# A change to a kernel

A Trainium2 kernel in raw Bass. Each change is traced through the code before it is run; then its result is given, and at the end why.

## The inputs

The reference program's inputs, by name, type and shape:

~~~text
x: float32 [2, 256, 256]
fside_BxSxS_0: float32 [2, 256, 256]
ctx_1024: float32 [2, 4096, 256]
L0_xattn_Wq: float32 [256, 256]
L0_xattn_bq: float32 [256]
L0_xattn_Wk: float32 [256, 256]
L0_xattn_bk: float32 [256]
L0_xattn_Wv: float32 [256, 256]
L0_xattn_bv: float32 [256]
L0_xattn_Wp: float32 [256, 256]
L0_xattn_bp: float32 [256]
L0_attn_q_w: float32 [256, 256]
L0_attn_q_b: float32 [256]
L0_attn_k_w: float32 [256, 256]
L0_attn_k_b: float32 [256]
L0_attn_v_w: float32 [256, 256]
L0_attn_v_b: float32 [256]
L0_attn_o_w: float32 [256, 256]
L0_attn_o_b: float32 [256]
L0_ffn_w1s: float32 [256, 1024]
L0_ffn_w2s: float32 [256, 1024]
L0_ffn_w3s: float32 [1024, 256]
L0_ffn_W1: float32 [8, 256, 1024]
L0_ffn_W2: float32 [8, 256, 1024]
L0_ffn_W3: float32 [8, 1024, 256]
L0_ffn_Wg: float32 [256, 8]
L1_xattn_w_q: float32 [256, 256]
L1_xattn_b_q: float32 [256]
L1_xattn_w_k: float32 [256, 256]
L1_xattn_b_k: float32 [256]
L1_xattn_w_v: float32 [256, 256]
L1_xattn_b_v: float32 [256]
L1_xattn_w_o: float32 [256, 256]
L1_xattn_b_o: float32 [256]
L1_attn_Wqkv: float32 [768, 256]
L1_attn_bqkv: float32 [768]
L1_attn_Wout: float32 [256, 256]
L1_attn_bout: float32 [256]
L1_attn_Wimp: float32 [1, 256]
L1_attn_bimp: float32 [1]
L1_attn_Walpha: float32 [16, 256]
L1_attn_balpha: float32 [16]
L1_attn_spike_threshold: float32 []
L1_attn_log_k: float32 [16]
L1_attn_qk_scale: float32 []
L1_ffn_W_r: float32 [256, 256]
L1_ffn_W_k: float32 [256, 256]
L1_ffn_W_v: float32 [256, 256]
L1_ffn_mu_r: float32 [256]
L1_ffn_mu_k: float32 [256]
L2_xattn_Wq: float32 [256, 256]
L2_xattn_bq: float32 [256]
L2_xattn_Aq: float32 [16, 256]
L2_xattn_Bq: float32 [256, 16]
L2_xattn_Wf: float32 [512, 256]
L2_xattn_bf: float32 [512]
L2_xattn_Af: float32 [16, 256]
L2_xattn_Bf: float32 [512, 16]
L2_xattn_Wp: float32 [256, 256]
L2_xattn_bp: float32 [256]
L2_xattn_Ap: float32 [16, 256]
L2_xattn_Bp: float32 [256, 16]
L2_attn_W_in: float32 [256, 1024]
L2_attn_conv_w: float32 [512, 1, 4]
L2_attn_conv_b: float32 [512]
L2_attn_W_x: float32 [512, 33]
L2_attn_W_dt: float32 [512, 1]
L2_attn_b_dt: float32 [512]
L2_attn_A_log: float32 [16]
L2_attn_D: float32 [512]
L2_attn_W_out: float32 [512, 256]
L2_ffn_Wg: float32 [256, 8]
L2_ffn_W1: float32 [8, 256, 1024]
L2_ffn_b1: float32 [8, 1024]
L2_ffn_W2: float32 [8, 1024, 256]
L2_ffn_b2: float32 [8, 256]
L3_xattn_q_w: float32 [256, 256]
L3_xattn_k_w: float32 [256, 256]
L3_xattn_norm_w: float32 [256]
L3_xattn_gate_w: float32 [256, 256]
L3_xattn_gate_b: float32 [256]
L3_attn_Wq: float32 [256, 512]
L3_attn_Wk: float32 [256, 512]
L3_attn_Wv: float32 [256, 512]
L3_attn_Wo: float32 [512, 256]
L3_ffn_Wq: float32 [256, 256]
L3_ffn_Wk_c: float32 [256, 64]
L3_ffn_Wv_c: float32 [256, 64]
L3_ffn_Wk: float32 [64, 256]
L3_ffn_Wv: float32 [64, 256]
L3_ffn_Wo: float32 [256, 256]
L3_ffn_W_shared_in: float32 [256, 1024]
L3_ffn_W_shared_out: float32 [512, 256]
L3_ffn_W1_shared: float32 [256, 1024]
L3_ffn_W2_experts: float32 [8, 512, 256]
L3_ffn_Wg_gate: float32 [256, 2]
L3_ffn_We_gate: float32 [256, 8]
L3_ffn_group_bias: float32 [2]
L3_ffn_expert_bias: float32 [8]
L3_ffn_norm1_w: float32 [256]
L3_ffn_norm2_w: float32 [256]
~~~

## The kernel

This version passes the check below. Parts that the changes do not touch are left out, as marked.

~~~python
from contextlib import ExitStack, contextmanager
import concourse.bass as bass
import numpy as np
from concourse import mybir
F32 = mybir.dt.float32
ACT = mybir.ActivationFunctionType
ALU = mybir.AluOpType
AX = mybir.AxisListType
P = 128
B = 2
T = 256
C = 256
H = 16
KC = C // P
NT = B * T // P
NTOK = B * T
TB = T // P
S = 4096
ST = S // P
E = 8
# ... lines 21 to 28 left out
def stage(nc, *names):
# ... lines 30 to 48 left out
class Steps:
    def __init__(self, engine, done):
        self.engine, self.done, self.n = engine, done, 0
    def __call__(self, instruction):
        self.n += 1
        instruction.then_inc(self.done, 1)
        self.engine.wait_ge(self.done, self.n)
# ... lines 56 to 58 left out
    def sb(self, name, shape, dt=F32):
# ... lines 60 to 65 left out
    def sb(self, name, shape, dt=F32):
        return self.es.enter_context(self.nc.sbuf_tensor(f"{self.prefix}_{name}", shape, dt))
    def ps(self, name, shape, dt=F32):
# ... lines 69 to 77 left out
        def _(sp):
            for dst, src in pairs[0::2]:
                sp.dma_start(dst, src).then_inc(loaded_sp, 16)
            if late:
                late[0].start(sp, late[1])
            sp.wait_ge(loaded_sp, 16 * len(pairs[0::2]))
        @block.scalar
        def _(act):
            for dst, src in pairs[1::2]:
                act.dma_start(dst, src).then_inc(loaded_act, 16)
            if pairs[1::2]:
                act.wait_ge(loaded_act, 16 * len(pairs[1::2]))
        @block.vector
        def _(dve):
            for n, one in enumerate(vector):
                one().then_inc(dve_done, 1)
                dve.wait_ge(dve_done, n + 1)
        @block.gpsimd
        def _(gp):
            for n, one in enumerate(pool_engine):
                one().then_inc(pool_done, 1)
                gp.wait_ge(pool_done, n + 1)
def load_ahead(sp, pairs, loaded):
    for dst, src in pairs:
        sp.dma_start(dst, src).then_inc(loaded, 16)
    if pairs:
        sp.wait_ge(loaded, 16 * len(pairs))
def normalize(nc, K, X, xn, xnT, eps, rms=False, w=None, fill=True, begin=(), late=(), await_loads=False, pool_engine=(), cast=None):
    with pool(nc, f"nrm{nc.next_id()}") as p:
# ... lines 107 to 114 left out
        with stage(nc, "dve_step", "var_ready", "sd_ready", "rows_ready", "turned", "stored", "pool_step") as \
                (block, dve_step, var_ready, sd_ready, rows_ready, turned, stored, pool_step):
            @block.sync
            def _(sp):
                K["weight_loads"].start(sp, begin)
                K["sp_loads"].start(sp, late)
                if await_loads:
                    K["weight_loads"].wait(sp)
            @block.gpsimd
            def _(gp):
                step = Steps(gp, pool_step)
                for one in pool_engine:
                    step(one())
                if cast:
                    K["weight_loads"].wait(gp)
                    step(cast())
            @block.vector
            def _(dve):
                step = Steps(dve, dve_step)
                for t in range(NT):
                    nc.vector.bn_stats(stats[:, t, :], X[:, t, :]).then_inc(dve_step, 1)
                step.n = NT
                dve.wait_ge(dve_step, step.n)
                for t in range(NT):
                    nc.vector.bn_aggr(mv[:, t, :], stats[:, t, :]).then_inc(dve_step, 1)
                step.n += NT
                dve.wait_ge(dve_step, step.n)
# ... lines 142 to 148 left out
                step(nc.vector.reciprocal(rstd[:], sd[:]))
                for t in range(NT):
# ... lines 151 to 153 left out
                    else:
                        nc.vector.tensor_scalar(xn[:, t, :], X[:, t, :], mv[:, t, 0:1], rstd[:, t:t + 1],
                                                ALU.subtract, ALU.mult).then_inc(rows_ready, 1)
# ... lines 157 to 160 left out
            def _(act):
                act.wait_ge(var_ready, 1)
                nc.scalar.activation(sd[:], var[:], ACT.Sqrt).then_inc(sd_ready, 1)
                if xnT is not None:
                    act.wait_ge(turned, 1)
                    nc.scalar.copy(xnT[:, 1, :], psT[:, 1, :]).then_inc(stored, 1)
            @block.tensor
            def _(pe):
                if xnT is None:
                    return
                for _ in range(10 if fill else 0):
                    nc.tensor.matmul(psI[:], K["ident16"], K["mask16_q"], start=True, stop=True)
                for t in range(NT):
                    pe.wait_ge(rows_ready, t + 1)
                    for k in range(KC):
                        last = nc.tensor.transpose(psT[:, k, t * P:(t + 1) * P], xn[:, t, k * P:(k + 1) * P], K["ident"])
# ... lines 177 to 188 stand in the diff
            @block.sync
            def _(sp):
                K["weight_loads"].start(sp, begin)
                load_ahead(sp, loads, loaded)
                if await_loads:
                    await_loads.wait(sp)
            @block.tensor
            def _(pe):
                for n, (_, _, terms, _, _) in enumerate(jobs):
                    if n >= ring:
                        pe.wait_ge(took[jobs[n - ring][4]], turn[n - ring] + 1)
                    for i, term in enumerate(terms):
                        if term[0] == "turn":
                            _, rows, at = term
                            last = nc.tensor.transpose(view(n)[:, at:at + rows.shape[0]], rows, K["ident"])
                        elif len(term) > 2:
                            lhsT, rhs, at, first, final = term
                            last = nc.tensor.matmul(view(n)[:, at:at + rhs.shape[1]], lhsT, rhs, start=first, stop=final)
                        else:
                            last = nc.tensor.matmul(view(n), *term, start=i == 0, stop=i == len(terms) - 1)
                    last.then_inc(product_ready, 1)
            @block.vector
            def _(dve):
                step = Steps(dve, dve_step)
                for one in vector:
                    step(one())
                for n, job in enumerate(jobs):
# ... lines 216 to 221 stand in the diff
                for one in scalar:
                    step(one())
                for n, job in enumerate(jobs):
# ... lines 225 to 230 stand in the diff
    return lambda ps, step: nc.scalar.copy(dst, ps)
def vadd(nc, dst, other):
    return lambda ps, step: nc.vector.tensor_tensor(dst, ps, other, ALU.add)
def vbias(nc, dst, bias):
    return lambda ps, step: nc.vector.tensor_scalar(dst, ps, bias, None, ALU.add)
def sbias(nc, dst, bias):
    return lambda ps, step: nc.scalar.activation(dst, ps, ACT.Identity, bias=bias)
def project_T(W, n_out, xT, evac, engine, cols=NTOK, kc=KC):
    return [(P, cols, [(W[:, k, m * P:(m + 1) * P], xT[:, k, 0:cols]) for k in range(kc)], evac(m), engine)
            for m in range(n_out // P)]
def project_rows(W, n_out, xT, evac, engine, bias=None, tiles=NT, kc=KC, ones=None):
    extra = [(ones, bias)] if bias is not None else []
    return [(P, n_out, [(xT[:, k, t * P:(t + 1) * P], W[:, k, 0:n_out]) for k in range(kc)] + extra, evac(t), engine)
            for t in range(tiles)]
# ... lines 245 to 251 left out
def store_parts(nc, K, jobs, SLOTS=6, loads=(), kept=(), follow=(), vector=()):
    made = [n for n, job in enumerate(jobs) if isinstance(job[2], list)]
    with pool(nc, f"prt{nc.next_id()}") as p:
# ... lines 255 to 259 left out
        def source(n):
            m, w, terms = jobs[n][0:3]
            return banks[0:m, made.index(n) % RING, 0:w] if n in made else terms
        with stage(nc, "product_ready", "first_ready", "rest_ready", "second_ready", "third_ready", "loaded",
                   "kept_ready", "kept_added", "dve_step", *[f"stored{i}" for i in range(SLOTS)]) as \
                (block, product_ready, first_ready, rest_ready, second_ready, third_ready, loaded, kept_ready, kept_added, dve_step, *stored):
            @block.tensor
            def _(pe):
                for r, n in enumerate(made):
                    m, w, terms, _, _ = jobs[n]
                    if r >= RING:
                        pe.wait_ge(rest_ready, made[r - RING] + 1)
                    for i, term in enumerate(terms):
                        last = nc.tensor.matmul(banks[0:m, r % RING, 0:w], *term, start=i == 0, stop=i == len(terms) - 1)
                    last.then_inc(product_ready, 1)
                for n, (terms, _, _) in enumerate(kept):
                    if n >= 2:
                        pe.wait_ge(kept_added, n - 1)
                    for i, term in enumerate(terms):
# ... lines 279 to 281 left out
            def _(act):
# ... lines 283 to 286 left out
                for n, (m, w, _, bias, _) in enumerate(jobs):
                    if n in made:
                        act.wait_ge(product_ready, made.index(n) + 1)
# ... lines 290 to 294 left out
                    else:
                        nc.scalar.activation(dst, src, ACT.Identity, bias=bias).then_inc(first_ready, 1)
# ... lines 297 to 300 left out
            def _(dve):
# ... lines 302 to 304 left out
                def third(n):
                    m, w = jobs[n][0:2]
                    dve.wait_ge(second_ready, n + 1)
                    nc.vector.tensor_tensor(parts[0:m, n % SLOTS, 2, 0:w], left[0:m, n % 2, 0:w], parts[0:m, n % SLOTS, 1, 0:w],
                                            ALU.subtract).then_inc(third_ready, 1)
                for n, (m, w, _, bias, _) in enumerate(jobs):
# ... lines 311 to 314 left out
                    if bias is None:
                        nc.vector.tensor_tensor(dst, src, first, ALU.subtract).then_inc(rest_ready, 1)
                    else:
                        nc.vector.scalar_tensor_tensor(out=dst, in0=src, scalar=bias, in1=first, op0=ALU.add, op1=ALU.subtract).then_inc(rest_ready, 1)
# ... lines 319 to 327 left out
            def _(sp):
                for dst, src in loads:
                    sp.dma_start(dst, src).then_inc(loaded, 16)
                for n, (m, w, _, _, dst) in enumerate(jobs):
                    sp.wait_ge(third_ready, n + 1)
                    sp.dma_start(dst, parts[0:m, n % SLOTS, :, 0:w]).then_inc(stored[n % SLOTS], 16)
                for i in range(min(SLOTS, len(jobs))):
                    sp.wait_ge(stored[i], 16 * len(range(i, len(jobs), SLOTS)))
                if loads:
                    sp.wait_ge(loaded, 16 * len(loads))
            @block.gpsimd
            def _(gp):
                for count, pairs in follow:
                    for i in range(min(SLOTS, count)):
                        gp.wait_ge(stored[i], 16 * len(range(i, count, SLOTS)))
                    K["pool_loads"].start(gp, pairs)
                K["pool_loads"].wait(gp)
# ... lines 345 to 379 left out
def long_attention(nc, K, items, outs, scale, key_loads, value_loads, blocks=(), blocks_before=None, lead=4):
    N, n = len(items), items[0].units
    G = N * n
# ... lines 383 to 392 left out
    with pool(nc, f"sta{nc.next_id()}") as p:
# ... lines 394 to 410 left out
        with stage(nc, "pool_step", "max_product", "score_ready", "max_taken", "max_ready", "max_split", "max_turned", "shifted", "probs_ready",
# ... lines 412 to 455 left out
            def _(pe):
# ... lines 457 to 494 left out
                def turn(h):
# ... lines 496 to 498 left out
                    if h:
                        pe.wait_ge(shifted, h)
# ... lines 501 to 509 left out
                for h in range(N):
                    for i, pair in enumerate(pairs):
                        units = [h * n + s for s in pair]
                        if i == 0:
                            pe.wait_ge(shifted, h + 1)
# ... lines 515 to 534 left out
            def _(dve):
                def take(u):
                    dve.wait_ge(max_product, u + 1)
                    view, into = items[u // n].maxima(u % n)[1]
                    nc.vector.tensor_reduce(into(parts[:, u // n % 2]), view(psA[:, u % 2, :]), AX.X, ALU.max).then_inc(max_taken, 1)
                    if (u + 1) % n == 0:
# ... lines 541 to 544 left out
                        nc.vector.tensor_reduce(neg[:, h % 2, :], parts[:, h % 2], AX.X, ALU.max, negate=True).then_inc(max_ready, 1)
                def shift(h):
                    dve.wait_ge(max_turned, h + 1)
                    nc.vector.tensor_copy(items[h].q[SHIFT:SHIFT + 3, :], psM[SHIFT:SHIFT + 3, 0:COLS * P]).then_inc(shifted, 1)
                def invert(g):
                    dve.wait_ge(sums_read, g + 1)
                    nc.vector.reciprocal(den[:, g % NR, :], den[:, g % NR, :]).then_inc(inverted, 1)
# ... lines 552 to 568 left out
            def _(act):
# ... lines 570 to 582 left out
                def exponential(u):
                    if u >= NP:
                        act.wait_ge(probs_used, u - NP + 1)
                    for i in range(halves[u % n]):
                        at = half_at(u) + i
                        act.wait_ge(score_ready, at + 1)
                        nc.scalar.activation(probs[:, u % NP, i * 512:(i + 1) * 512], psS[:, at % 2, :], ACT.Exp, scale=scale).then_inc(probs_ready, 1)
# ... lines 590 to 603 left out
            def _(gp):
# ... lines 605 to 608 left out
                def split_block(m):
# ... lines 610 to 616 left out
                    nc.gpsimd.tensor_tensor(third, left[:], second, ALU.subtract).then_inc(block_split, 1)
# ... lines 618 to 631 left out
def short_attention(nc, K, q, k, v, attT, scale, mask, HP, next_loads=()):
    spare = HP == 32
    N, QUADS, LEAD, NP = B * H // 2, B * H // 4, 3, 4
# ... lines 635 to 637 left out
    W = 3 * P if mask else 2 * T
# ... lines 639 to 664 left out
            def _(sp):
                load_ahead(sp, next_loads, next_loaded)
# ... lines 667 to 859 left out
class Weights:
# ... lines 861 to 865 left out
        self.loads = [(self.tile[:, a:b], arrays[name][:, a:b]) for a, b in zip(cut, cut[1:]) if b > a]
# ... lines 867 to 869 left out
    def __getitem__(self, key):
        at, shape = self.specs[key]
# ... lines 872 to 876 left out
def add_to_residual(nc, K, X, W, attT, kc, bias, begin=()):
    gemms(nc, K, project_rows(W, C, attT, lambda t: vadd(nc, X[:, t, :], X[:, t, :]), "v",
                           bias=bias, kc=kc, ones=K["ones"][0:1, :]), begin=begin)
def heads_T(nc, W, bias, xT, dst, kc=KC, extra=None):
# ... lines 881 to 903 left out
    return [(P, P * min(4, tiles), [("turn", rows[:, t0 + t, k * P:(k + 1) * P], t * P) for t in range(min(4, tiles))],
             evac(k, t0), engine) for t0 in range(0, tiles, 4) for k in range(width // P)]
def project_context(nc, K, w, q_jobs, cxT, keys_at, scrv, clears, early, follow):
# ... lines 907 to 910 left out
    with pool(nc, f"prj{nc.next_id()}") as p:
# ... lines 912 to 916 left out
        with stage(nc, "padded", "key_product", "value_product", "first_ready", "rest_ready", "second_ready", "third_ready",
# ... lines 918 to 920 left out
            def bias(n):
# ... lines 922 to 966 left out
            def _(act):
                def second(n):
                    act.wait_ge(rest_ready, n + 1)
                    nc.scalar.copy(parts[:, n % KSLOTS, 1, :], left[:, n % 2, :]).then_inc(second_ready, 1)
                for n in range(NK):
                    act.wait_ge(key_product, n + 1)
                    if n >= KSLOTS:
                        act.wait_ge(keys_stored[n % KSLOTS], 16 * (n // KSLOTS))
                    nc.scalar.activation(parts[:, n % KSLOTS, 0, :], psK[:, n % KRING, :], ACT.Identity, bias=bias(n)).then_inc(first_ready, 1)
                    if n:
                        second(n - 1)
                second(NK - 1)
# ... lines 979 to 1042 left out
        V = [p.sb("V0", [P, ST, P])]
# ... lines 1044 to 1135 left out
def channel_mix(nc, K, X, arrays, specs, own, ahead):
    with pool(nc, "l1f") as p:
# ... lines 1138 to 1151 left out
            def _(dve):
                step = Steps(dve, dve_step)
                step(nc.vector.memset(prev[:].rearrange("p k (b t) -> p k b t", b=B)[:, :, :, 0], 0.0))
                for k in range(KC):
                    step(nc.vector.tensor_copy(prev[:, k, :].rearrange("p (b t) -> p b t", b=B)[:, :, 1:T],
                                               xnT[:, k, :].rearrange("p (b t) -> p b t", b=B)[:, :, 0:T - 1]))
                step(nc.vector.tensor_scalar(om[:], w["mu"], -1.0, 1.0, ALU.mult, ALU.add))
                for dst, at in ((xr, 0), (xk, KC)):
                    for k in range(KC):
                        step(nc.vector.tensor_scalar(dst[:, k, :], prev[:, k, :], om[:, at + k:at + k + 1], None, ALU.mult))
                        step(nc.vector.scalar_tensor_tensor(out=dst[:, k, :], in0=xnT[:, k, :], scalar=w["mu"][:, at + k:at + k + 1],
                                                            in1=dst[:, k, :], op0=ALU.mult, op1=ALU.add))
# ... lines 1164 to 1170 left out
        def gate(t):
# ... lines 1172 to 1180 left out
        self.loads = self.w.loads + [(self.shared[:, i, :], arrays["W"][E * P:, i * KC * FF:(i + 1) * KC * FF]) for i in range(3)]
# ... lines 1182 to 1186 left out
        self.loads = self.w.loads + list(zip((x[:] for x in self.first), self.sources(0)))
    def sources(self, e):
        return [self.arrays[n][bass.ds(e, 1)].rearrange("o (k p) n -> p (o k) n", p=P) for n in ("M1", "M2")]
def routed_geglu(nc, K, X, arrays, specs, own, ahead):
    SLOTS = NT + E - 1
    RING = 3
    with pool(nc, "l0f") as p:
# ... lines 1194 to 1229 left out
        with pool(nc, "exp") as p2:
# ... lines 1231 to 1235 left out
            with stage(nc, "dve_step", "cleared", "chosen_ready", "counts_ready", "spots_ready", "spread", "spread_copied", "index_ready",
# ... lines 1237 to 1241 left out
                loaded = K["expert_loads"]
                @block.gpsimd
                def _(gp):
                    nc.gpsimd.memset(zero[:], 0.0).then_inc(cleared, 1)
                    gp.wait_ge(index_ready, 1)
                    for s in range(SLOTS):
                        if s >= RING:
                            gp.wait_ge(rows_ready, s - RING + 1)
                        gp.indirect_dma_start(fetched[s % RING][:].rearrange("p i n -> p (i n)"), None, arrays["W"],
                                              bass.IndirectOffsetOnAxis(index[:, s:s + 1], 0)).then_inc(loaded[s % RING], 16)
                    for i in range(RING):
                        gp.wait_ge(loaded[i], 16 * len(range(i, SLOTS, RING)))
# ... lines 1254 to 1441 left out
def hyperbolic_attention(nc, K, X, arrays, specs, own, ahead):
    NQ = 2 * H
    NAMES = ("qE", "kE", "qH", "kH")
    with pool(nc, "l1a") as p:
        w = K["ahead"]["L1_attn"]
        gates = p.sb("gates", [P, NT, H + 1])
# ... lines 1448 to 1452 left out
        with pool(nc, "l1b") as p1:
# ... lines 1454 to 1468 left out
            ones = K["ones"][0:1, :]
# ... lines 1470 to 1479 left out
            def flat(x):
                return x[:].rearrange("p t h -> p (t h)")
# ... lines 1482 to 1488 left out
                def _(gp):
                    gp.wait_ge(om_ready, 1)
                    nc.gpsimd.tensor_tensor(heads("qE")[:, :, :, 0:16], qk[:, :, of["q"], :], over(om[:], 16), ALU.mult).then_inc(plain_ready, 1)
                    gp.wait_ge(plain_ready, 1)
                @block.scalar
                def _(act):
                    nc.scalar.activation(sq[:], qk[:], ACT.Square).then_inc(squares_ready, 1)
                    act.wait_ge(sums_ready, 1)
                    nc.scalar.activation(norm[:], norm[:], ACT.Sqrt).then_inc(norms_ready, 1)
                    nc.scalar.copy(heads("kE")[:, :, :, 0:16], qk[:, :, of["k"], :])
                    act.wait_ge(times_in, 1)
                    for n in ("q", "k"):
                        nc.scalar.activation(heads(n + "H")[:, :, :, 0], time[:, :, of[n]], ACT.Sqrt, bias=K["ones"][:, 0:1]).then_inc(times_ready, 1)
                    act.wait_ge(times_ready, 2)
# ... lines 1503 to 1542 left out
def hyperbolic_softmax(nc, K, turned, coef, spikes, v, attT, ahead):
    PAIRS, QUADS, W, SLOTS = B * H // 2, B * H // 4, 3 * P, 3
# ... lines 1545 to 1553 left out
    with pool(nc, "hyp") as p:
# ... lines 1555 to 1570 left out
        with stage(nc, "spikes_spread", "spikes_copied", "hyper_ready", "reach_ready", "root_in", "root_ready", "sum_ready", "log_ready", "square_ready",
# ... lines 1572 to 1577 left out
            def _(sp):
                load_ahead(sp, ahead, ahead_loaded)
            @block.tensor
            def _(pe):
# ... lines 1582 to 1599 left out
                def turn(k):
# ... lines 1601 to 1604 left out
                            last = nc.tensor.transpose(pair("turn", k)[:, j, i * P:(i + 1) * P], D[:, 2 * k + j, i * P:(i + 1) * P], K["ident"])
# ... lines 1606 to 1688 left out
            def _(gp):
                for b in range(B):
                    for k in range(b * HALF, (b + 1) * HALF):
                        gp.wait_ge(root_ready, k + 1)
                        nc.gpsimd.tensor_tensor(line(D, k), line(D, k), line(R, k), ALU.add).then_inc(sum_ready, 1)
                    for k in range(b * HALF, (b + 1) * HALF):
                        gp.wait_ge(log_ready, k + 1)
                        nc.gpsimd.tensor_tensor(line(R, k), line(D, k), line(D, k), ALU.mult).then_inc(square_ready, 1)
# ... lines 1697 to 1737 left out
def pooled_attention(nc, K, X, arrays, specs, own, ahead):
    NKT = TB + ST
    with pool(nc, "l3x") as p:
# ... lines 1741 to 1750 left out
        with pool(nc, "l3y") as p1:
# ... lines 1752 to 1756 left out
            gemms(nc, K, project_T(w["q"], C, znT, lambda m: vcopy(nc, q1[:, m, :]), "v")
                  + project_rows(w["gate"], C, xnT, lambda t: (lambda ps, step: nc.scalar.activation(alpha[:, t, :], ps, ACT.Sigmoid)), "s",
                                 bias=w["gate_b"], ones=K["ones"][0:1, :]))
            gemms(nc, K, project_T(w["k"], C, q1, lambda m: vcopy(nc, q2[:, m, :]), "v"), await_loads=K["sp_loads"])
        pooled_softmax(nc, K, X, xn, q2, alpha, zn, znT, cx, cxT, context_loads(1), turned_context(arrays, cxT, 1, "ctxQ"), NKT, K["begin"]["L3_attn"])
def pooled_softmax(nc, K, X, xn, q2, alpha, zn, znT, cx, cxT, next_loads, turned_loads, NKT, begin):
# ... lines 1763 to 1772 left out
    def by_dve(kind, u):
        return u == SU if kind == "score" else u % 2 == 1
    def taken(n, dve):
        return sum(1 for kind, _, u in order[:n + 1] if by_dve(kind, u) == dve)
    with pool(nc, "l3z") as p:
# ... lines 1778 to 1785 left out
        with stage(nc, "next_loaded", "turned_loaded", "unit_ready", "dve_took", "act_took", "top_step", "top_ready", "exp_ready", "h_ready",
# ... lines 1787 to 1789 left out
            def _(sp):
                for dst, src in next_loads:
                    sp.dma_start(dst, src).then_inc(next_loaded, 16)
                sp.wait_ge(unit_ready, place["score", TB - 1, SU] + 1)
                for dst, src in turned_loads:
                    sp.dma_start(dst, src).then_inc(turned_loaded, 16)
                K["weight_loads"].start(sp, begin)
                sp.wait_ge(next_loaded, 16 * len(next_loads))
                sp.wait_ge(turned_loaded, 16 * len(turned_loads))
# ... lines 1799 to 1856 left out
            def _(dve):
                tops_done = Steps(dve, top_step)
                blend = Steps(dve, blend_step)
                for n, (kind, i, u) in enumerate(order):
                    dst = destination(kind, i, u)
                    if by_dve(kind, u):
                        dve.wait_ge(unit_ready, n + 1)
                        if kind == "score":
                            nc.vector.tensor_tensor(sc[:, i % 2, S:S + T], banks[:, n % RING, 0:T], K["mask_q"][:, i % TB, :], ALU.add).then_inc(dve_took, 1)
                            dve.wait_ge(dve_took, taken(n, True))
                        else:
                            nc.vector.tensor_copy(dst, banks[:, n % RING, 0:dst.shape[-1]]).then_inc(dve_took, 1)
                    if kind == "score":
                        src = dst if u < SU else sc[:, i % 2, S:S + T]
                        if u < SU:
                            dve.wait_ge(act_took, taken(n, False))
                        tops_done(nc.vector.tensor_reduce(tops[:, i % 2, u:u + 1], src, AX.X, ALU.max))
                        if u == SU:
                            if i >= 2:
                                dve.wait_ge(exp_ready, i - 1)
                            tops_done(nc.vector.tensor_reduce(top[:, i % 2:i % 2 + 1], tops[:, i % 2, :], AX.X, ALU.max, negate=True))
                            nc.vector.tensor_scalar(top[:, i % 2:i % 2 + 1], top[:, i % 2:i % 2 + 1], 1.0 / 16.0, None, ALU.mult).then_inc(top_ready, 1)
                    if kind == "probs" and u == PU - 1:
                        dve.wait_ge(h_ready, i + 1)
                        dve.wait_ge(exp_ready, i + 1)
# ... lines 1882 to 1888 left out
def state_space(nc, K, X, arrays, specs, own, ahead):
# ... lines 1890 to 1892 left out
    with pool(nc, "l2s") as p:
# ... lines 1894 to 1922 left out
        with stage(nc, "act_done") as (block, act_done):
            @block.scalar
            def _(act):
                for m in range(CH):
                    nc.scalar.activation(xs[:, m, :], conv[:, m, :], ACT.Silu).then_inc(act_done, 1)
                act.wait_ge(act_done, CH)
# ... lines 1929 to 1936 left out
        with pool(nc, "l2r") as p2:
            psB = p2.ps("psB", [P, AHEAD, 512])
            with stage(nc, "act_step", "soft_ready", "dve_step", "spread", "rows_copied") as (block, act_step, soft_ready, dve_step, spread, rows_copied):
                @block.tensor
                def _(pe):
                    for s in range(AHEAD):
                        spread_row(psB[:, s, :], 1 + s).then_inc(spread, 1)
                @block.scalar
                def _(act):
                    step = Steps(act, act_step)
                    step(nc.scalar.activation(delta[:], raw[:], ACT.Abs))
                    step(nc.scalar.activation(delta[:], delta[:], ACT.Exp, scale=-1.0))
                    nc.scalar.activation(delta[:], delta[:], ACT.Ln, bias=K["ones"][:, 0:1]).then_inc(soft_ready, 1)
                @block.vector
                def _(dve):
                    step = Steps(dve, dve_step)
                    for s in range(AHEAD):
                        dve.wait_ge(spread, s + 1)
                        nc.vector.tensor_copy(rowsB[:, s, :], psB[:, s, :]).then_inc(rows_copied, 1)
                    dve.wait_ge(act_step, 1)
                    step(nc.vector.tensor_scalar(raw[:], raw[:], 0.0, None, ALU.max))
                    dve.wait_ge(soft_ready, 1)
                    step(nc.vector.tensor_tensor(delta[:], delta[:], raw[:], ALU.add))
                    step(nc.vector.tensor_tensor(dx[:], delta[:], xs[:], ALU.mult))
                    dve.wait_ge(rows_copied, AHEAD)
        with pool(nc, "l2t") as p2:
# ... lines 1963 to 1969 left out
            N = NS * CH
            with stage(nc, "input_spread", "input_copied", "reader_spread", "skip_ready", "starts_cleared", "input_ready", "decay_ready", "states_ready",
# ... lines 1972 to 1977 left out
                def _(sp):
                    load_ahead(sp, ahead, ahead_loaded)
# ... lines 1980 to 2002 left out
                def _(act):
                    act.wait_ge(starts_cleared, 1)
                    for i in range(N):
# ... lines 2006 to 2008 left out
                        nc.scalar.activation(after_first(decay[:, i % 2, :]), after_first(delta[:, m, :]), ACT.Exp, scale=A[:, s:s + 1]).then_inc(decay_ready, 1)
# ... lines 2010 to 2018 left out
                def _(gp):
                    for i in range(N):
                        s, m = i // CH, i % CH
                        if s >= AHEAD:
                            gp.wait_ge(input_copied, s - AHEAD + 1)
                        if i >= 3:
                            gp.wait_ge(states_ready, i - 2)
                        nc.gpsimd.tensor_tensor(u[:, i % 3, :], rowsB[:, s % ROWS, :], dx[:, m, :], ALU.mult).then_inc(input_ready, 1)
                @block.vector
                def _(dve):
# ... lines 2029 to 2054 left out
                    for m in range(CH):
                        dve.wait_ge(summed, N - CH + m + 1)
                        nc.vector.tensor_tensor(yT[:, m, :], psY[:, m, :], z[:, m, :], ALU.mult).then_inc(dve_step, 1)
                    dve.wait_ge(dve_step, CH)
        gemms(nc, K, project_rows(w["out"], C, yT, lambda t: vadd(nc, X[:, t, :], X[:, t, :]), "v", kc=CH))
def expert_choice(nc, K, X, arrays, specs, own, ahead):
    RING = 3
    with pool(nc, "l2f") as p:
# ... lines 2063 to 2072 left out
        rank = p.sb("rank", [P, E, NT])
# ... lines 2074 to 2084 left out
        with pool(nc, "l2e") as p2:
# ... lines 2086 to 2091 left out
            with stage(nc, "spread", "spread_copied", "counted", "ranked", "placed", "scaled_ready", "gathered", "gathered_copied", "turned", "turned_copied",
# ... lines 2093 to 2096 left out
                def _(sp):
                    for e in range(1, E):
                        if e >= RING:
                            sp.wait_ge(rows_ready, e - RING + 1)
                        for dst, src in zip((W1[e % RING][:], W2[e % RING][:]), sources(e)):
                            sp.dma_start(dst, src).then_inc(loaded[e % RING], 16)
                    for i in range(RING):
                        sp.wait_ge(loaded[i], 32 * len(range(i or RING, E, RING)))
                @block.tensor
                def _(pe):
# ... lines 2107 to 2124 left out
                    def inner(e):
                        pe.wait_ge(gathered_copied, e + 1)
                        if e:
                            pe.wait_ge(loaded[e % RING], 32 * len(range(e % RING or RING, e + 1, RING)))
# ... lines 2129 to 2133 left out
                    def outer(e):
# ... lines 2135 to 2137 left out
                        nc.tensor.matmul(psR[:, 0:C], K["ones"][0:1, :], w["b2"][0:1, e * C:(e + 1) * C], start=False, stop=True).then_inc(rows_ready, 1)
# ... lines 2139 to 2165 left out
                def _(gp):
                    nc.gpsimd.memset(zero[:], 0.0).then_inc(cleared, 1)
                @block.scalar
                def _(act):
# ... lines 2170 to 2182 left out
                    for e in range(E):
                        for f in range(FC):
                            act.wait_ge(inner_ready, 2 * e + f // 4 + 1)
                            nc.scalar.activation(hT[:, f, :], psH[:, f // 4, f % 4, :], ACT.Gelu, bias=w["b1"][:, e * FC + f:e * FC + f + 1]).then_inc(gelu_ready, 1)
# ... lines 2187 to 2191 left out
                def _(dve):
                    def count(e):
# ... lines 2194 to 2196 left out
                        for t in range(NT):
                            nc.vector.tensor_scalar(junk[:, 2 * t, :], scores[:, e % 2, :], score[:, e, t:t + 1], 0.0, ALU.is_gt, ALU.add,
                                                    accum_out=over[:, e, t:t + 1]).then_inc(counted, 1)
                            nc.vector.scalar_tensor_tensor(out=junk[:, 2 * t + 1, :], in0=scores[:, e % 2, :], scalar=score[:, e, t:t + 1], in1=w["before"][:, t, :],
                                                           op0=ALU.is_equal, op1=ALU.mult, accum_out=same[:, e, t:t + 1]).then_inc(counted, 1)
                        dve.wait_ge(counted, 2 * NT * (e + 1))
                        nc.vector.tensor_tensor(rank[:, e, :], over[:, e, :], same[:, e, :], ALU.add).then_inc(ranked, 1)
# ... lines 2204 to 2238 left out
def rope_and_groups(nc, K, X, arrays, specs, own, ahead):
    HID = 512
    HC = HID // P
    with pool(nc, "l3f") as p:
        w = own or Weights(nc, p, "L3_ffn", arrays, specs)
        we = Weights(nc, p, "L3_ffn_experts", arrays, specs, now=False)
# ... lines 2245 to 2247 left out
        x1T = p.sb("x1T", [P, KC, NTOK])
        with pool(nc, "l3g") as p1:
# ... lines 2250 to 2260 left out
            gemms(nc, K, [(64, NTOK, [(w[n][:, k, :], xnT[:, k, :]) for k in range(KC)], vcopy(nc, dst[:, 0, :]), "v")
# ... lines 2262 to 2271 left out
            gemms(nc, K, project_T(w["q"], C, xnT, straight(qT), "v") + project_T(w["k"], C, lowk, straight(kT), "v", kc=1)
                  + project_T(w["qx"], C, xnT, crossed(qT, 0), "v") + project_T(w["kx"], C, lowk, crossed(kT, KC), "v", kc=1))
            def spread(src, dst, bias):
                return [(P, NTOK, [(w["spread"][:, m % 2, :], src[:, m // 2, :])],
                         (vcopy, scopy)[m % 2](nc, dst[:, m, :]) if bias is None else (vbias, sbias)[m % 2](nc, dst[:, m, :], bias), "vs"[m % 2]) for m in range(4)]
            gemms(nc, K, spread(qT, q, None) + spread(kT, k, K["lift"][:, 0:1])
                  + project_rows(w["v"], 512, lowv, lambda t: vadd(nc, v[:, t, :], w["bv"]), "v", kc=1))
            short_attention(nc, K, q, k, v, attT, 0.25, False, 32, we.loads)
            gemms(nc, K, project_rows(w["o"], C, attT, lambda t: vadd(nc, s1[:, t, :], xn[:, t, :]), "v", kc=4))
        normalize(nc, K, s1, x1, x1T, 1e-6, rms=True, w=w["norm1_w"])
        acc = p.sb("acc", [P, NT, C])
        sil = p.sb("sil", [P, 2 * HC, NTOK])
# ... lines 2284 to 2297 stand in the diff
                                                                            op0=ALU.mult, op1=ALU.add)), "v")
                 for e in range(E) for t in range(NT)])
        normalize(nc, K, acc, s1, None, 1e-6, rms=True, w=w["norm2_w"])
        with stage(nc, "added") as (block, added):
            @block.vector
            def _(dve):
                nc.vector.tensor_tensor(X[:], X[:], s1[:], ALU.add).then_inc(added, 1)
                dve.wait_ge(added, 1)
def group_weights(nc, p, logit, gate):
    G, EG = 2, E // 2
# ... lines 2308 to 2357 stand in the diff
    [("L0_xattn", lambda *args: cross_attention(*args, "L0_xattn"), None)],
    [("L0_attn", alibi_attention, None), ("L0_ffn", routed_geglu, RoutedExperts)],
    [("L1_xattn", lambda *args: cross_attention(*args, "L1_xattn"), None)],
    [("L1_attn", hyperbolic_attention, None), ("L1_ffn", channel_mix, early("L1_ffn"))],
    [("L2_xattn", lora_attention, None), ("L2_attn", state_space, early("L2_attn")), ("L2_ffn", expert_choice, ChoosingExperts)],
    [("L3_xattn", pooled_attention, None)],
    [("L3_attn", complex_attention, None), ("L3_ffn", rope_and_groups, early("L3_ffn"))],
]
def turned_context(arrays, cxT, b, name="ctxT"):
    return [(cxT[:, k, n:n + S // 2], arrays[name][b, k * P:(k + 1) * P, n:n + S // 2]) for n in (0, S // 2) for k in range(KC)]
def tiles_ahead(nc, arrays, specs):
# ... lines 2369 to 2374 left out
    begin = {name: tiles[name].loads for name in ("L0_attn", "L1_xattn", "L1_attn", "L2_xattn", "L3_xattn", "L3_attn")}
    begin["L1_xattn"] = begin["L1_xattn"] + turned_context(arrays, tiles["L1_context"], 0)
    begin["L2_xattn"] = begin["L2_xattn"] + [(tiles["L2_side"][:, t, :], arrays["ctx"][t // TB, (t % TB) * P:(t % TB + 1) * P, :]) for t in range(NT)]
    begin["L3_xattn"] = begin["L3_xattn"] + turned_context(arrays, tiles["L3_context"], 0, "ctxQ")
    return tiles, begin
def build(nc, x, out, arrays, specs, layers=None):
    with nc.semaphore("sp_loads") as sp_loads, nc.semaphore("weight_loads") as weight_loads, nc.semaphore("pool_loads") as pool_loads, ExitStack() as fetches, pool(nc, "top") as p:
        X = p.sb("X", [P, NT, C])
        const = Weights(nc, p, "consts", arrays, specs, now=False)
        K = {k: const[k] for k in specs["consts"]}
        K["pool_loads"] = Loads(pool_loads)
        K["expert_loads"] = [fetches.enter_context(nc.semaphore(f"expert_loads{i}")) for i in range(3)]
        K["sp_loads"] = Loads(sp_loads)
        K["weight_loads"] = Loads(weight_loads)
        K["ahead"], K["begin"] = tiles_ahead(nc, arrays, specs)
# ... lines 2390 to 2398 left out
        K["open"] = lambda vector, pool_engine, pairs: load(
            nc, const.loads + [(X[:, t, :], x[t // TB, (t % TB) * P:(t % TB + 1) * P, :]) for t in range(NT)] + pairs, vector, pool_engine)
# ... lines 2401 to 2408 left out
            def _(sp):
                for t in range(NT):
                    sp.dma_start(out[t // TB, (t % TB) * P:(t % TB + 1) * P, :], X[:, t, :]).then_inc(stored, 16)
                sp.wait_ge(stored, 16 * NT)
# ... lines 2413 to 2459 left out
    for _ in range(3):
# ... lines 2461 to 2599 left out
~~~

## The check

Each version is built for the chip and then run in the instruction-level simulator with its race detector on. The run must end, and the outputs must be finite and agree with the reference within bounds. A version can fail by a data race, a semaphore race, a deadlock, NaN or inf, wrong values, a read of memory that it has not written, or a refusal by the build. The simulator fills memory that was never written with NaN and refuses most reads of bytes that still belong to an earlier tile.

## Change 1, to the kernel above

~~~diff
--- before.py
+++ after.py
@@ -177,12 +177,12 @@
                 last.then_inc(turned, 1)
                 for _ in range(6 if fill else 0):
                     nc.tensor.matmul(psI[:], K["ident16"], K["mask16_q"], start=True, stop=True)
-def gemms(nc, K, jobs, ring=4, loads=(), vector=(), scalar=(), await_loads=None, begin=()):
+def gemms(nc, K, jobs, ring=4, loads=(), vector=(), scalar=(), await_loads=None, begin=(), beside=None):
     with pool(nc, f"gem{nc.next_id()}") as p:
         banks = p.ps("banks", [P, ring, 512])
         turn = [sum(1 for j in jobs[:n] if j[4] == jobs[n][4]) for n in range(len(jobs))]
-        with stage(nc, "product_ready", "dve_took", "act_took", "dve_step", "act_step", "loaded") as \
-                (block, product_ready, dve_took, act_took, dve_step, act_step, loaded):
+        with stage(nc, "product_ready", "dve_took", "act_took", "dve_step", "act_step", "loaded", "asked", "answered") as \
+                (block, product_ready, dve_took, act_took, dve_step, act_step, loaded, asked, answered):
             took = {"v": dve_took, "s": act_took}
             def view(n):
                 return banks[0:jobs[n][0], n % ring, 0:jobs[n][1]]
@@ -216,6 +216,9 @@
                     if job[4] == "v":
                         dve.wait_ge(product_ready, n + 1)
                         job[3](view(n), step).then_inc(dve_took, 1)
+                if beside:
+                    dve.wait_ge(dve_took, sum(job[4] == "v" for job in jobs))
+                    beside[0](dve, step, asked, answered)
             @block.scalar
             def _(act):
                 step = Steps(act, act_step)
@@ -225,6 +228,8 @@
                     if job[4] == "s":
                         act.wait_ge(product_ready, n + 1)
                         job[3](view(n), step).then_inc(act_took, 1)
+                        if beside and turn[n] == 0:
+                            beside[1](act, asked, answered)
 def vcopy(nc, dst):
     return lambda ps, step: nc.vector.tensor_copy(dst, ps)
 def scopy(nc, dst):
@@ -2284,14 +2289,13 @@
         hT = p.sb("hT", [P, 2 * HC, NTOK])
         logit = p.sb("logit", [P, NT, 2 + E])
         gate = p.sb("gate", [P, NT, E])
-        gemms(nc, K, [(P, NTOK, [(we[n][:, k, m * P:(m + 1) * P], x1T[:, k, :]) for k in range(KC)],
-                       (lambda ps, step, i=i, m=m: nc.scalar.activation(sil[:, i * HC + m, :], ps, ACT.Silu)), "s")
-                      for i, n in enumerate(("in", "w1")) for m in range(HC)]
-              + project_rows(we["gates"], 2 + E, x1T, lambda t: vcopy(nc, logit[:, t, :]), "v", bias=we["bgates"], ones=K["ones"][0:1, :]))
+        gemms(nc, K, project_rows(we["gates"], 2 + E, x1T, lambda t: vcopy(nc, logit[:, t, :]), "v", bias=we["bgates"], ones=K["ones"][0:1, :])
+              + [(P, NTOK, [(we[n][:, k, m * P:(m + 1) * P], x1T[:, k, :]) for k in range(KC)],
+                  (lambda ps, step, i=i, m=m: nc.scalar.activation(sil[:, i * HC + m, :], ps, ACT.Silu)), "s")
+                 for i, n in enumerate(("in", "w1")) for m in range(HC)], beside=group_weights(nc, p, logit, gate))
         gemms(nc, K, [(P, NTOK, [(we[n][:, k, HID + m * P:HID + (m + 1) * P], x1T[:, k, :]) for k in range(KC)],
                        (lambda ps, step, i=i, m=m: nc.vector.tensor_tensor(hT[:, i * HC + m, :], ps, sil[:, i * HC + m, :], ALU.mult)), "v")
                       for i, n in enumerate(("in", "w1")) for m in range(HC)])
-        group_weights(nc, p, logit, gate)
         gemms(nc, K, project_rows(we["out"], C, hT, lambda t: vadd(nc, acc[:, t, :], x1[:, t, :]), "v", kc=HC)
               + [(P, C, [(hT[:, HC + k, t * P:(t + 1) * P], we["w2"][:, e * HC + k, :]) for k in range(HC)],
                   (lambda ps, step, e=e, t=t: nc.vector.scalar_tensor_tensor(out=acc[:, t, :], in0=ps, scalar=gate[:, t, e:e + 1], in1=acc[:, t, :],
@@ -2308,50 +2312,47 @@
     names = ("gmax", "gsum", "gp", "emax", "esum", "ep", "prob", "rank", "cmp")
     shapes = ((P, NT), (P, NT), (P, NT, G), (P, NT, G), (P, NT, G), (P, NT, E), (P, NT, E), (P, NT, E), (P, NT, E))
     gmax, gsum, gp, emax, esum, ep, prob, rank, cmp = (p.sb(n, list(s)) for n, s in zip(names, shapes))
-    with stage(nc, "dve_step", "shifted", "exp_ready") as (block, dve_step, shifted, exp_ready):
-        @block.scalar
-        def _(act):
-            act.wait_ge(shifted, 2)
-            nc.scalar.activation(gp[:], gp[:], ACT.Exp).then_inc(exp_ready, 1)
-            nc.scalar.activation(ep[:], ep[:], ACT.Exp).then_inc(exp_ready, 1)
-        @block.vector
-        def _(dve):
-            V = nc.vector
-            step = Steps(dve, dve_step)
-            def by_group(x):
-                return x[:].rearrange("p t (g e) -> p (t g) e", g=G)
-            def each(x, n):
-                return x.unsqueeze(2).to_broadcast([P, x.shape[1], n])
-            def flat(x):
-                return x[:].rearrange("p t g -> p (t g)")
-            step(V.tensor_reduce(gmax[:], logit[:, :, 0:G], AX.X, ALU.max))
-            V.tensor_tensor(gp[:], logit[:, :, 0:G], each(gmax[:], G), ALU.subtract).then_inc(shifted, 1)
-            step(V.tensor_copy(ep[:], logit[:, :, G:G + E]))
-            step(V.tensor_reduce(flat(emax), by_group(ep), AX.X, ALU.max))
-            V.tensor_tensor(by_group(ep), by_group(ep), each(flat(emax), EG), ALU.subtract).then_inc(shifted, 1)
-            dve.wait_ge(exp_ready, 2)
-            step(V.tensor_reduce(gsum[:], gp[:], AX.X, ALU.add))
-            step(V.reciprocal(gsum[:], gsum[:]))
-            step(V.tensor_tensor(gp[:], gp[:], each(gsum[:], G), ALU.mult))
-            step(V.tensor_reduce(flat(esum), by_group(ep), AX.X, ALU.add))
-            step(V.reciprocal(esum[:], esum[:]))
-            step(V.tensor_tensor(by_group(prob), by_group(ep), each(flat(esum), EG), ALU.mult))
-            step(V.tensor_tensor(emax[:, :, 1], gp[:, :, 1], gp[:, :, 0], ALU.is_gt))
-            step(V.tensor_scalar(emax[:, :, 0], emax[:, :, 1], -1.0, 1.0, ALU.mult, ALU.add))
-            step(V.tensor_tensor(gp[:], gp[:], emax[:], ALU.mult))
-            step(V.tensor_tensor(by_group(prob), by_group(prob), each(flat(gp), EG), ALU.mult))
-            step(V.memset(rank[:], 0.0))
-            for e in range(E):
-                it = prob[:, :, e:e + 1].to_broadcast([P, NT, E])
-                step(V.tensor_tensor(cmp[:], it, prob[:], ALU.is_gt))
-                step(V.tensor_tensor(rank[:], rank[:], cmp[:], ALU.add))
-                if e + 1 < E:
-                    n = E - 1 - e
-                    it = prob[:, :, e:e + 1].to_broadcast([P, NT, n])
-                    step(V.tensor_tensor(cmp[:, :, e + 1:], it, prob[:, :, e + 1:], ALU.is_equal))
-                    step(V.tensor_tensor(rank[:, :, e + 1:], rank[:, :, e + 1:], cmp[:, :, e + 1:], ALU.add))
-            step(V.tensor_scalar(rank[:], rank[:], 2.0, None, ALU.is_lt))
-            step(V.tensor_tensor(gate[:], prob[:], rank[:], ALU.mult))
+    def by_act(act, asked, answered):
+        act.wait_ge(asked, 2)
+        nc.scalar.activation(gp[:], gp[:], ACT.Exp).then_inc(answered, 1)
+        nc.scalar.activation(ep[:], ep[:], ACT.Exp).then_inc(answered, 1)
+    def by_dve(dve, step, asked, answered):
+        V = nc.vector
+        def by_group(x):
+            return x[:].rearrange("p t (g e) -> p (t g) e", g=G)
+        def each(x, n):
+            return x.unsqueeze(2).to_broadcast([P, x.shape[1], n])
+        def flat(x):
+            return x[:].rearrange("p t g -> p (t g)")
+        step(V.tensor_reduce(gmax[:], logit[:, :, 0:G], AX.X, ALU.max))
+        V.tensor_tensor(gp[:], logit[:, :, 0:G], each(gmax[:], G), ALU.subtract).then_inc(asked, 1)
+        step(V.tensor_copy(ep[:], logit[:, :, G:G + E]))
+        step(V.tensor_reduce(flat(emax), by_group(ep), AX.X, ALU.max))
+        V.tensor_tensor(by_group(ep), by_group(ep), each(flat(emax), EG), ALU.subtract).then_inc(asked, 1)
+        dve.wait_ge(answered, 2)
+        step(V.tensor_reduce(gsum[:], gp[:], AX.X, ALU.add))
+        step(V.reciprocal(gsum[:], gsum[:]))
+        step(V.tensor_tensor(gp[:], gp[:], each(gsum[:], G), ALU.mult))
+        step(V.tensor_reduce(flat(esum), by_group(ep), AX.X, ALU.add))
+        step(V.reciprocal(esum[:], esum[:]))
+        step(V.tensor_tensor(by_group(prob), by_group(ep), each(flat(esum), EG), ALU.mult))
+        step(V.tensor_tensor(emax[:, :, 1], gp[:, :, 1], gp[:, :, 0], ALU.is_gt))
+        step(V.tensor_scalar(emax[:, :, 0], emax[:, :, 1], -1.0, 1.0, ALU.mult, ALU.add))
+        step(V.tensor_tensor(gp[:], gp[:], emax[:], ALU.mult))
+        step(V.tensor_tensor(by_group(prob), by_group(prob), each(flat(gp), EG), ALU.mult))
+        step(V.memset(rank[:], 0.0))
+        for e in range(E):
+            it = prob[:, :, e:e + 1].to_broadcast([P, NT, E])
+            step(V.tensor_tensor(cmp[:], it, prob[:], ALU.is_gt))
+            step(V.tensor_tensor(rank[:], rank[:], cmp[:], ALU.add))
+            if e + 1 < E:
+                n = E - 1 - e
+                it = prob[:, :, e:e + 1].to_broadcast([P, NT, n])
+                step(V.tensor_tensor(cmp[:, :, e + 1:], it, prob[:, :, e + 1:], ALU.is_equal))
+                step(V.tensor_tensor(rank[:, :, e + 1:], rank[:, :, e + 1:], cmp[:, :, e + 1:], ALU.add))
+        step(V.tensor_scalar(rank[:], rank[:], 2.0, None, ALU.is_lt))
+        step(V.tensor_tensor(gate[:], prob[:], rank[:], ALU.mult))
+    return by_dve, by_act
 def early(name):
     return lambda nc, p, arrays, specs: Weights(nc, p, name, arrays, specs, now=False)
 GROUPS = [
~~~

### Trace

1. The hunks in order.
   - `gemms` gains `beside=None`. Its stage gains semaphores `asked` and `answered`.
   - The DVE block, after its job loop, waits `dve_took` and calls `beside[0]`.
   - The ACT block calls `beside[1]` after the "s" job whose `turn[n] == 0`.
   - In `rope_and_groups` the first `gemms` lists the four gate jobs first and the eight Silu jobs after, and passes `beside=group_weights(nc, p, logit, gate)`. The later standalone call is removed.
   - `group_weights` loses its own stage. It allocates nine small tiles and returns `by_dve, by_act`, with `shifted` now `asked` and `exp_ready` now `answered`.

2. Job list. `project_rows` with `tiles=NT=4` gives n = 0..3, engine "v", 128 rows by 10 columns. `HC = 512 // 128 = 4` and two names give n = 4..11, engine "s", 512 columns. `turn` is 0,1,2,3 for the "v" jobs and 0..7 for n = 4..11. The test `turn[n] == 0` sits inside `if job[4] == "s"`, so n = 0 does not trigger it. It fires once, at n = 4. A double call would spoil the Exp, and none occurs.

3. Does the bank ring still hold with the engines swapped? `banks[..., n % 4, ...]`.
   - n = 0..3: no wait, banks 0..3.
   - n = 4, bank 0: `pe.wait_ge(took["v"], turn[0] + 1)`, so `dve_took >= 1`, the copy of job 0.
   - n = 7, bank 3: `dve_took >= 4`.
   - n = 8, bank 0: `took["s"] >= turn[4] + 1 = 1`, the Silu of job 4.
   - n = 11, bank 3: `act_took >= 4`.
   
   Each reader waits for `product_ready >= n + 1`, and the increment rides on the last matmul of the job. DVE may read bank 1 while PE writes bank 0, which are different banks. ACT reads bank 0 for job 4 only after product 5, and PE reached that only after DVE had left bank 0. No two engines share a bank unordered.

4. Is there a circular wait? DVE runs jobs 0..3, needing `product_ready` 1..4, which PE gives without any wait. DVE then waits `dve_took >= 4`: `sum(job[4] == "v")` is 4 and the four copies supply exactly that. ACT waits `product_ready >= 5`, does Silu 4 with `act_took` to 1, then `act.wait_ge(asked, 2)`. DVE's path to `asked` = 2 uses only `dve_step` and `dve_took`, never an ACT result. DVE then waits `answered >= 2`, and ACT gives both from the two Exp activations. Meanwhile PE can finish job 8 (`act_took` 1), then waits for `act_took >= 2` at job 9, which ACT gives once it leaves `by_act`. PE owes DVE nothing by then. No cycle exists, and job 11 ends with `act_took` 8.

5. Who writes `logit` before `by_dve` reads it? The four `vcopy` writes increment `dve_took`, and the Vector page of the Trainium skill warns that following on the same engine does not make a read-after-write safe. The added `dve.wait_ge(dve_took, 4)` stands before `V.tensor_reduce(gmax[:], ...)`, so all four rows have completed. Without that line this would be a race; with it the question is answered.

6. The hand-over of `gp` and `ep`. `gmax` is stepped before the subtraction into `gp`, which increments `asked` to 1. `ep` is copied and stepped, `emax` is reduced and stepped, then the subtraction in `ep` brings `asked` to 2. Both increments are required for value 2, so neither can be missing when ACT passes. ACT writes `gp` and `ep` in place, one increment of `answered` each, total 2. DVE's next read of `gp` follows `dve.wait_ge(answered, 2)`. `emax` is rewritten later, and its reader, the `ep` subtraction, had finished before `asked` reached 2.

7. Semaphore meaning. `asked` is raised only by DVE and awaited only by ACT at its full total of 2. `answered` is raised only by ACT and awaited only by DVE at 2. `dve_took` gains a waiter at 4 and no new incrementer. `dve_step`: this call has `vector=()`, so `step.n` starts at 0, and the evacuations used here ignore `step`. The `Steps` object passed to `by_dve` counts 1, 2, 3 with a wait each, so counter and semaphore agree through the E loop. In other `gemms` calls the two new semaphores stay at zero. The body of `stage` is left out; it takes names of any number, and the printed `store_parts` stage asks for 15 with six slots, against 8 here.

8. The E loop at its ends. e = 0: `cmp` full, `rank` full, then n = 7 columns from 1. e = 3: n = 4 columns from 4. e = 7: `e + 1 < E` is false, only the first pair. Every op is inside `step`, so the single `cmp` buffer is safe. `rank` is set to 0.0 before the first add, and `prob` is wholly written before the comparisons. The arithmetic is the old text, re-indented.

9. Lifetimes and arguments. `group_weights(nc, p, logit, gate)` is evaluated before `gemms` opens its pool, and allocates in the `l3f` pool, where it did before. The tiles now live through two more `gemms`, whose printed allocation is PSUM only. No name is repeated, and the peak in SBUF is the same set. Calls match signatures: `beside[0](dve, step, asked, answered)` and `beside[1](act, asked, answered)`.

10. What did the removed block order? It stood between the second and third `gemms`. The second uses `sil` and writes `hT`, never `gate`. The third reads `gate` on DVE; the last write of `gate` is inside `step`, so DVE awaits it within the first stage, two stages earlier. `sil` is still written whole in the first stage, n = 4..11 covering indices 0..7.

11. Operand legality. Exp runs on SBUF tiles on ACT, between Silus; the skill states that a load is placed where one is needed. DVE ops are the former ones. The inputs `we["gates"]`, `we["bgates"]` and `x1T` were complete before this stage in either order, since both job kinds already shared it.

12. Weighing. No fault has emerged. The riskiest new access is DVE's reduction over `logit` directly behind the PSUM copies, closed by `dve.wait_ge(dve_took, sum(...))`. Next is ACT's mid-loop wait for `asked`, which depends on gate jobs placed first in the list. The forecast is that the version runs to its end with matching values.

Verdict before the run: it passes the check (chance of passing: 93 in 100).

### Result

The version passed the check.

## Why change 1 passed

A near version failed with a data race:

~~~text
RaceCondition: Single-core race (core 0)
READ(l3f_logit) without proper synchronization with prior op WRITE(l3f_logit) which is DVE instruction #2105, but this READ is only synchronized with DVE instructions through #2104.
Prior Instruction I-26460 : DVE TensorCopy wait:S[product_ready_26415]>=1 out=[dt.float32@l3f_logit_set:[[40, 128], [1, 10]]] in=[dt.float32@gem26414_banks_set:[[2048, 128], [1, 10]]]  update:S[dve_took_26415]++1
Current Instruction I-26467 : DVE TensorReduce out=[dt.float32@l3f_gmax_set:[[4, 128], [1, 4]]] in=[dt.float32@l3f_logit_set:[[40, 128], [10, 4], [1, 2]]] op=AluOpType.max axis=AxisListType.X  update:S[dve_step_26415]++1
~~~

From that version to this one:

~~~diff
--- before.py
+++ after.py
@@ -218,4 +218,5 @@
                         job[3](view(n), step).then_inc(dve_took, 1)
                 if beside:
+                    dve.wait_ge(dve_took, sum(job[4] == "v" for job in jobs))
                     beside[0](dve, step, asked, answered)
             @block.scalar
~~~

The easiest place to break is the first instruction of `by_dve`. `step(V.tensor_reduce(gmax[:], logit[:, :, 0:G], AX.X, ALU.max))` now follows the four gate copies in one DVE stream. Those copies increment only `dve_took`, and the job loop never waits for it on DVE. Before the change, the reduction ran in a later stage.

The line that holds is `dve.wait_ge(dve_took, sum(job[4] == "v" for job in jobs))`. The four "v" jobs make it a wait for 4, so every row of `logit` is written first.

The near version lacks exactly this line. Its message pairs I-26460, the TensorCopy into `l3f_logit` that waits `product_ready` >= 1 (job 0), with I-26467, the TensorReduce from `l3f_logit` into `l3f_gmax`. The read was ordered only through DVE instruction #2104, and the write is #2105. The message shows the checker's rule: program order on DVE does not cover a read after a write.

The Vector page of the Trainium skill says the same of silicon, but adds that one intervening DVE op removed the stale read. On a chip the likely exposed pair is therefore job 3's copy, which directly precedes the reduction; not run.

The ACT exchange also holds: `asked` reaches 2 from DVE alone, and ACT returns `answered` 2.

The trace in hindsight. The forecast was right. Step 5 decided it: it named the read of `logit` behind the copies, the added wait for 4, and the race that would follow without it. The near version's message confirms that.

The recounts agree: `turn[n] == 0` fires on the "s" side only at n = 4; job 8 needs `act_took` 1 and job 11 needs 4; `gemms` asks for 8 semaphores against 15 in `store_parts`; e = 3 leaves 4 columns.

Step 7 touches the left-out body of `stage`, and step 11 leans on the old stage for the loaded weights. The pass settles both for this build and simulator, together with the doubt about a circular wait in step 4. It settles nothing about the chip.

To carry over. When work from a later stage is moved behind the evacuations of the same engine, check that a wait (such as one for the full count of the semaphore those evacuations increment) or an explicit drain orders this engine behind them before it reads what they wrote. Program order on the Vector engine does not make that read safe.
